# A change to a kernel

A Trainium2 kernel in raw Bass. Each change is traced through the code before it is run; then its result is given, and at the end why.

## The inputs

The reference program's inputs, by name, type and shape:

~~~text
L0_attn_values: float32 [8, 256, 128]
L0_attn_input_weights: float32 [128, 128]
L0_attn_output_weight: float32 [128, 128]
L0_ffn_centroids: float32 [8, 128]
L0_ffn_ln_g: float32 [8, 128]
L0_ffn_ln_b: float32 [8, 128]
L0_ffn_W1: float32 [8, 128, 512]
L0_ffn_b1: float32 [8, 512]
L0_ffn_W2: float32 [8, 512, 128]
L0_ffn_b2: float32 [8, 128]
~~~

## The kernel

This version passes the check below.

~~~python
import concourse.bass as bass
from concourse import mybir
from contextlib import ExitStack
ATTN_STD = (1.0, 2.0, 4.0, 8.0)
ATTN_OFFSET = (-1.0, -2.0, -4.0, -8.0)
def attention_moe_block(nc, x_d, wi_d, wo_d, cent_d, lng_d, lnb_d, w1_d, b1_d, w2_d, b2_d, toep_d, out_d):
    fp32, bf16, f16, i32 = mybir.dt.float32, mybir.dt.bfloat16, mybir.dt.float16, mybir.dt.int32
    u32 = mybir.dt.uint32
    ALU, ACT, AX = mybir.AluOpType, mybir.ActivationFunctionType, mybir.AxisListType
    P = 128
    B, L, D = x_d.shape
    E, _, F = w1_d.shape
    T = B * L
    NT = T // P
    FB = F // P
    CAP = NT + E - 1
    NG = len(ATTN_STD)
    HD = D // (2 * NG)
    HALF = NT // 2
    NB = HALF // 2
    EPS = 1e-5
    S = 64.0
    ROW = D + 4
    CE = D + E
    NR = 2 * E + FB * E
    REGION = T + P
    SPARE = CAP - NT
    NOWHERE = 2 * T
    GT = 4
    rows_dram = nc.dram_tensor("expert_rows", [E * REGION + SPARE * P, ROW], fp32, kind="Internal").ap()
    b2_dram = nc.dram_tensor("b2_parts", [3, E, D], bf16, kind="Internal").ap()
    x_view = x_d.rearrange("b l d -> (b l) d").rearrange("(t p) d -> p t d", p=P)
    out_rows = out_d.rearrange("b l d -> (b l) d")
    ctx = ExitStack()
    with ctx:
        def sb(name, shape, dt=fp32):
            return ctx.enter_context(nc.sbuf_tensor(name, shape, dt))
        def sem(name):
            return ctx.enter_context(nc.semaphore(name))
        bank = [ctx.enter_context(nc.psum_tensor(f"bank{i}", [P, 512], fp32)) for i in range(8)]
        ident = sb("ident", [P, P])
        ones_bf = sb("ones_bf", [P, P], bf16)
        before = sb("before", [P, P], bf16)
        tile_no = sb("tile_no", [1, CAP])
        tile_thr = sb("tile_thr", [P, NT])
        first_wt = sb("first_wt", [P, E])
        region0 = sb("region0", [P, E])
        pad = sb("pad", [P, SPARE, ROW])
        ones_e = sb("ones_e", [P, E])
        eps_t = sb("eps_t", [P, 4])
        cent = sb("cent", [E, D])
        small = sb("small", [NR, D])
        smallT = sb("smallT", [P, NR])
        centring = sb("centring", [P, CE])
        wi = sb("wi", [P, D])
        wo = sb("wo", [P, D])
        wxc = sb("wxc", [P, CE])
        woc = sb("woc", [P, CE])
        toep = sb("toep", [P, NG, 3 * P])
        w1 = sb("w1", [P, E, F])
        w1s = sb("w1s", [P, E * F])
        w1p = w1s[:, :].bitcast(f16).rearrange("p (e f k c) -> p e f k c", e=E, f=FB, k=2)
        w2 = sb("w2", [P, E * FB * D])
        b1s = sb("b1s", [P, E * FB])
        b2 = sb("b2", [E, D])
        b2r = sb("b2r", [E, 2, D])
        b2e = sb("b2e", [E, 3, D], bf16)
        b2p = sb("b2p", [3, 2 * E * F], bf16)
        ones3 = sb("ones3", [3, P], bf16)
        gS = sb("gS", [P, E])
        x = sb("x", [P, NT, D])
        xT = sb("xT", [P, NT, P])
        v = sb("v", [P, NT, D])
        xc = sb("xc", [P, NT, E])
        att = sb("att", [P, 4, NB, D])
        attT = sb("attT", [P, 4, NB, P])
        st1 = sb("st1", [P, NT, 6])
        mv1 = sb("mv1", [P, NT, 2])
        rs1 = sb("rs1", [P, NT])
        sq_junk = sb("sq_junk", [P, D])
        sq_junk2 = sb("sq_junk2", [P, D])
        ssq2 = sb("ssq2", [P, NT])
        ssq = sb("ssq", [P, NT])
        rso = sb("rso", [P, NT])
        x1 = sb("x1", [P, NT, ROW])
        ocr = sb("ocr", [P, NT, E])
        lg = sb("lg", [P, NT, E])
        colsum = sb("colsum", [P, 1])
        csum = sb("csum", [E, 1])
        mx = sb("mx", [P, NT])
        key = sb("key", [P, NT, E])
        hot = sb("hot", [P, 4, 2 * GT + 1, E], bf16)
        base = sb("base", [P, 5, E])
        posf = sb("posf", [P, NT, E])
        pos = sb("pos", [P, NT], i32)
        free_i = sb("free_i", [1, E], i32)
        count = sb("count", [1, E])
        cmpt = sb("cmpt", [1, E, NT])
        ntile = sb("ntile", [1, E])
        tend = sb("tend", [1, E])
        skip = sb("skip", [1, E])
        past = sb("past", [1, CAP, E])
        jump = sb("jump", [1, CAP, E])
        ef = sb("ef", [1, CAP])
        rf = sb("rf", [1, CAP])
        etab = sb("etab", [1, CAP], i32)
        rtab = sb("rtab", [1, CAP], i32)
        xg = sb("xg", [P, CAP, ROW])
        xn = sb("xn", [P, 3, D])
        xh = sb("xh", [P, 2, P], f16)
        xl = sb("xl", [P, 2, P], f16)
        h = sb("h", [P, 3, FB, P])
        z = sb("z", [P, 2, D])
        st3 = sb("st3", [P, 2, 6])
        mv3 = sb("mv3", [P, 2, 2])
        sd3 = sb("sd3", [P, 2])
        rs3 = sb("rs3", [P, 2])
        nm3 = sb("nm3", [P, 2])
        zn = sb("zn", [P, 2, D])
        o = sb("o", [P, CAP, D])
        l_cent, l_small, l_wi, l_wo, l_toep = sem("l_cent"), sem("l_small"), sem("l_wi"), sem("l_wo"), sem("l_toep")
        l_x = [sem(f"l_x{q}") for q in range(4)]
        l_w1 = [sem(f"l_w1{q}") for q in range(2)]
        l_w2, l_b2 = sem("l_w2"), sem("l_b2")
        c_pool, c_dve, c_pad, p_b2, s_b2, l_b2p = (sem("c_pool"), sem("c_dve"), sem("c_pad"), sem("p_b2"), sem("s_b2"),
                                                   sem("l_b2p"))
        p_cent, p_wi, p_T, p_w, p_wo, p_woc, p_smallT = (sem("p_cent"), sem("p_wi"), sem("p_T"), sem("p_w"), sem("p_wo"),
                                                        sem("p_woc"), sem("p_smallT"))
        p_gS, p_w1h, p_w1l, p_b1, p_b1s = (sem("p_gS"), sem("p_w1h"), sem("p_w1l"),
                                                  sem("p_b1"), sem("p_b1s"))
        a_mean, a_st, a_var, a_sd, a_rs = sem("a_mean"), sem("a_st"), sem("a_var"), sem("a_sd"), sem("a_rs")
        a_T, a_Te, a_v, a_ve, a_c, a_ce = (sem("a_T"), sem("a_Te"), sem("a_v"), sem("a_ve"), sem("a_c"), sem("a_ce"))
        a_o, a_sq, a_osd, a_ors, a_x1, a_oc, a_oe = (sem("a_o"), sem("a_sq"), sem("a_osd"), sem("a_ors"),
                                                     sem("a_x1"), sem("a_oc"), sem("a_oe"))
        a_var2, a_sd2, a_row, a_lg = sem("a_var2"), sem("a_sd2"), sem("a_row"), sem("a_lg")
        s_rows, s_pad = sem("s_rows"), sem("s_pad")
        r_key, r_place, r_dve, r_hot, r_rank, r_pos, r_free, r_tab = (sem("r_key"), sem("r_place"), sem("r_dve"), sem("r_hot"), sem("r_rank"), sem("r_pos"),
                                                     sem("r_free"), sem("r_tab"))
        g_x = [sem(f"g_x{i}") for i in range(2)]
        s_out = sem("s_out")
        e_xn, e_xT, e_xh, e_xl, e_h1a, e_h1b, e_ha, e_hb = (
            sem("e_xn"), sem("e_xT"), sem("e_xh"), sem("e_xl"), sem("e_h1a"), sem("e_h1b"),
            sem("e_ha"), sem("e_hb"))
        e_nm = sem("e_nm")
        e_y, e_z, e_st, e_var, e_sd, e_rs, e_zn, e_o = (sem("e_y"), sem("e_z"), sem("e_st"), sem("e_var"),
                                                       sem("e_sd"), sem("e_rs"), sem("e_zn"), sem("e_o"))
        bT = [bank[0], bank[1]]
        bV = [bank[2], bank[3]]
        bC = [bank[4], bank[5]]
        bO = [bank[6], bank[7], bank[2], bank[3]]
        def pair(b):
            return b[:, 0:2 * CE].rearrange("p (t c) -> p t c", c=CE)
        rank = bank[0][:, 0:(GT + 1) * E].rearrange("p (t e) -> p t e", e=E)
        b1_ps = bank[4][:, 0:E * FB]
        psX = [bank[0], bank[1]]
        psHa = [bank[2], bank[3]]
        psHb = [bank[4], bank[5]]
        psY = [bank[6], bank[7]]
        def otiles(n):
            hf, qb, bp = n // 4, (n // 2) % 2, n % 2
            t0 = HALF * hf + qb + 4 * bp
            return t0, t0 + 2
        def gtiles(gr):
            t0 = HALF * (gr // 2) + gr % 2
            return slice(t0, t0 + 7, 2)
        def table_values(table, engine, largest):
            return nc.values_load_multi_w_load_instructions(
                table[0:1, :], engines=(engine,), min_val=0, max_val=largest,
                skip_runtime_bounds_check_because="sums of counts of at most T tokens, cut at the last expert")[1]
        def of_expert(weights, width, offset, first, size):
            last = 4 * (E - 1) * width + first + size
            return weights[:, :].bitcast(mybir.dt.uint8)[:, first:last][:, bass.ds(offset, size)]
        def pad_experts(queue, experts):
            queue.wait_ge(c_pad, 2)
            queue.wait_ge(r_free, 1)
            for e in experts:
                row = queue.value_load(free_i[0:1, e:e + 1], min_val=e * REGION, max_val=e * REGION + T)
                queue.dma_start(rows_dram[bass.ds(row, P), :], pad[:, 0, :]).then_inc(s_pad, 16)
        block = ctx.enter_context(nc.Block())
        @block.sync
        def _(sp):
            def load_x(q):
                sp.dma_start(x[:, 4 * q:4 * q + 4, :], x_view[:, 4 * q:4 * q + 4, :]).then_inc(l_x[q], 16)
            load_x(0)
            sp.dma_start(wi[:, :], wi_d).then_inc(l_wi, 16)
            load_x(1)
            sp.dma_start(toep[:, :, :], toep_d.rearrange("p (g c) -> p g c", g=NG)).then_inc(l_toep, 16)
            load_x(2)
            sp.dma_start(small[0:E, :], lng_d).then_inc(l_small, 16)
            sp.dma_start(small[E:2 * E, :], lnb_d).then_inc(l_small, 16)
            sp.dma_start(small[2 * E:NR, :], b1_d.rearrange("e (f p) -> (e f) p", p=P)).then_inc(l_small, 16)
            load_x(3)
            sp.dma_start(b2[:, :], b2_d).then_inc(l_b2, 16)
            for q in range(2):
                sp.dma_start(w1[:, 4 * q:4 * q + 4, :], w1_d[4 * q:4 * q + 4].rearrange("e d f -> d e f"))\
                    .then_inc(l_w1[q], 16)
            sp.dma_start(w2[:, :].rearrange("p (e f d) -> p e f d", e=E, f=FB),
                         w2_d.rearrange("e (f p) d -> p e f d", p=P)).then_inc(l_w2, 16)
            sp.wait_ge(p_b2, 5)
            sp.dma_start(b2_dram.rearrange("k e d -> e k d"), b2e[:, :, :]).then_inc(s_b2, 16)
            sp.wait_ge(s_b2, 16)
            sp.dma_start(b2p[:, :].rearrange("k (e c) -> k e c", e=E)[:, :, 0:D], b2_dram).then_inc(l_b2p, 16)
            sp.wait_ge(c_pad, 2)
            sp.dma_start(rows_dram[E * REGION:E * REGION + SPARE * P, :].rearrange("(s p) c -> p s c", p=P),
                         pad[:, :, :]).then_inc(s_pad, 16)
            pad_experts(sp, range(0, E // 2))
            sp.wait_ge(r_tab, 2)
            first_row = table_values(rtab, mybir.EngineType.SP, E * REGION + SPARE * P - P)
            sp.wait_ge(s_rows, 16 * NT)
            sp.wait_ge(s_pad, 16 * (E + 1))
            for j in range(CAP):
                if j >= 2:
                    sp.wait_ge(g_x[j % 2], 16 * (j // 2))
                sp.dma_start(xg[:, j, :], rows_dram[bass.ds(first_row[j], P), :]).then_inc(g_x[j % 2], 16)
        @block.gpsimd
        def _(pool):
            g = nc.gpsimd
            g.memset(ident[:, :], 0.0).then_inc(c_pool, 1)
            g.memset(before[:, :], 1.0).then_inc(c_pool, 1)
            pool.wait_ge(c_pool, 2)
            g.affine_select(out=ident[:, :], in_=ident[:, :], compare_op=ALU.not_equal, fill=1.0, base=0,
                            pattern=[[-1, P]], channel_multiplier=1).then_inc(c_pool, 1)
            g.affine_select(out=before[:, :], in_=before[:, :], compare_op=ALU.is_gt, fill=0.0, base=0,
                            pattern=[[1, P]], channel_multiplier=-1).then_inc(c_pool, 1)
            g.iota(tile_no[:, :], pattern=[[1, CAP]], base=0, channel_multiplier=0,
                   allow_small_or_imprecise_dtypes=True).then_inc(c_pool, 1)
            g.iota(tile_thr[:, :], pattern=[[P, NT]], base=0, channel_multiplier=0,
                   allow_small_or_imprecise_dtypes=True).then_inc(c_pool, 1)
            g.iota(first_wt[:, :], pattern=[[-1, E]], base=E, channel_multiplier=0,
                   allow_small_or_imprecise_dtypes=True).then_inc(c_pool, 1)
            g.iota(region0[:, :], pattern=[[REGION, E]], base=0, channel_multiplier=0,
                   allow_small_or_imprecise_dtypes=True).then_inc(c_pool, 1)
            g.iota(x1[:, :, ROW - 1].bitcast(i32), pattern=[[P, NT]], base=0, channel_multiplier=1)\
                .then_inc(c_pool, 1)
            g.memset(pad[:, :, 0:ROW - 1], 0.0).then_inc(c_pad, 1)
            g.iota(pad[:, :, ROW - 1].bitcast(i32), pattern=[[0, SPARE]], base=NOWHERE, channel_multiplier=0)\
                .then_inc(c_pad, 1)
            pool.wait_ge(l_b2, 16)
            g.tensor_scalar(b2r[:, 0, :], b2[:, :], S, 1.0, ALU.mult, ALU.mult).then_inc(p_b2, 1)
            pool.wait_ge(p_b2, 1)
            g.tensor_copy(b2e[:, 0, :], b2r[:, 0, :]).then_inc(p_b2, 1)
            pool.wait_ge(p_b2, 2)
            g.tensor_tensor(b2r[:, 1, :], b2r[:, 0, :], b2e[:, 0, :], ALU.subtract).then_inc(p_b2, 1)
            pool.wait_ge(p_b2, 3)
            g.tensor_copy(b2e[:, 1, :], b2r[:, 1, :]).then_inc(p_b2, 1)
            pool.wait_ge(p_b2, 4)
            g.tensor_tensor(b2e[:, 2, :], b2r[:, 1, :], b2e[:, 1, :], ALU.subtract).then_inc(p_b2, 1)
            for gr in range(4):
                pool.wait_ge(a_mean, 4)
                pool.wait_ge(a_row, gr + 1)
                pool.wait_ge(r_pos, gr + 1)
                for k, t in enumerate(range(NT)[gtiles(gr)]):
                    g.indirect_dma_start(
                        out=rows_dram, out_offset=bass.IndirectOffsetOnAxis(
                            ap=pos[:, 4 * gr + k:4 * gr + k + 1].bitcast(u32), axis=0),
                        in_=x1[:, t, :], in_offset=None).then_inc(s_rows, 16)
            for j in range(CAP):
                pool.wait_ge(e_zn, j + 1)
                g.tensor_tensor(o[:, j, :], zn[:, j % 2, :], xg[:, j, 0:D], ALU.add).then_inc(e_o, 1)
                pool.wait_ge(e_o, j + 1)
                g.indirect_dma_start(out=out_rows, out_offset=bass.IndirectOffsetOnAxis(
                                         ap=xg[:, j, ROW - 1:ROW].bitcast(u32), axis=0),
                                     in_=o[:, j, :], in_offset=None, bounds_check=T - 1, oob_is_err=False)\
                    .then_inc(s_out, 16)
            pool.wait_ge(s_out, 16 * CAP)
        @block.scalar
        def _(act):
            s = nc.scalar
            act.dma_start(cent[:, :], cent_d).then_inc(l_cent, 16)
            act.dma_start(wo[:, :], wo_d).then_inc(l_wo, 16)
            act.wait_ge(c_dve, 4)
            s.activation(sq_junk[:, 0:1], eps_t[:, 0:1], ACT.Sqrt, bias=eps_t[:, 0:1])
            def evac_T(n):
                dst = xT[:, 4 * n:4 * n + 4, :] if n < 4 else attT[:, n - 4, :, :]
                act.wait_ge(a_T, n + 1)
                s.activation(dst, bT[n % 2][:, :].rearrange("p (t c) -> p t c", c=P), ACT.Copy).then_inc(a_Te, 1)
            def sd_1(q):
                act.wait_ge(a_var, 4 * q + 4)
                s.activation(rs1[:, 4 * q:4 * q + 4], mv1[:, 4 * q:4 * q + 4, 1], ACT.Sqrt, bias=eps_t[:, 0:1])\
                    .then_inc(a_sd, 1)
            def evac_C(c):
                act.wait_ge(a_c, c + 1)
                s.activation(att[:, c, :, :], bC[c % 2][:, :].rearrange("p (b d) -> p b d", d=D), ACT.Copy)\
                    .then_inc(a_ce, 1)
            def o_stats(n):
                act.wait_ge(a_o, n + 1)
                for k, t in enumerate(otiles(n)):
                    if 2 * n + k:
                        act.wait_ge(a_sq, 2 * n + k)
                    s.activation(sq_junk[:, :], pair(bO[n % 4])[:, k, 0:D], ACT.Square, accum_out=ssq[:, t:t + 1])\
                        .then_inc(a_sq, 1)
                t0, t1 = otiles(n)
                act.wait_ge(a_sq, 2 * n + 2)
                s.activation(rso[:, t0:t1 + 1:2], ssq[:, t0:t1 + 1:2], ACT.Sqrt, bias=eps_t[:, 0:1], scale=1.0 / D)\
                    .then_inc(a_osd, 1)
            def x1_var(n):
                act.wait_ge(a_x1, 2 * n + 2)
                for k, t in enumerate(otiles(n)):
                    if 2 * n + k:
                        act.wait_ge(a_var2, 2 * n + k)
                    s.activation(sq_junk2[:, :], x1[:, t, 0:D], ACT.Square, bias=mv1[:, t, 0:1], scale=-1.0,
                                 accum_out=ssq2[:, t:t + 1]).then_inc(a_var2, 1)
            def sd_2(gr):
                t0 = HALF * (gr // 2) + gr % 2
                act.wait_ge(a_var2, 4 * gr + 4)
                var = ssq2[:, t0:t0 + 7:2]
                s.activation(x1[:, t0:t0 + 7:2, D + 2], var, ACT.Sqrt, bias=eps_t[:, 1:2], scale=1.0 / (D * S ** 2))\
                    .then_inc(a_sd2, 1)
                s.activation(x1[:, t0:t0 + 7:2, D + 1], var, ACT.Sqrt, bias=eps_t[:, 2:3], scale=(1.0 + EPS) / D)\
                    .then_inc(a_sd2, 1)
            def w1_high(e):
                act.wait_ge(l_w1[e // 4], 16)
                act.wait_ge(p_gS, 1)
                s.activation(w1p[:, e, :, 0, :], w1[:, e, :].rearrange("p (f c) -> p f c", f=FB), ACT.Copy, scale=gS[:, e:e + 1])\
                    .then_inc(p_w1h, 1)
            evac_T(0)
            sd_1(0)
            evac_T(1)
            sd_1(1)
            evac_T(2)
            sd_1(2)
            evac_T(3)
            sd_1(3)
            for e in range(2):
                w1_high(e)
            evac_C(0)
            for e in range(2, 4):
                w1_high(e)
            evac_C(1)
            w1_high(4)
            evac_T(4)
            evac_T(5)
            o_stats(0)
            o_stats(1)
            w1_high(5)
            x1_var(0)
            x1_var(1)
            sd_2(0)
            evac_C(2)
            o_stats(2)
            o_stats(3)
            evac_C(3)
            evac_T(6)
            x1_var(2)
            x1_var(3)
            sd_2(1)
            evac_T(7)
            for n in range(4, 8):
                o_stats(n)
                if n in (5, 7):
                    x1_var(n - 1)
                if n == 5:
                    x1_var(5)
                    sd_2(2)
            x1_var(7)
            sd_2(3)
            w1_high(6)
            w1_high(7)
            pad_experts(act, range(E // 2, E))
            def high(j):
                act.wait_ge(e_xT, j + 1)
                if j >= 2:
                    act.wait_ge(e_h1b, j - 1)
                s.activation(xh[:, j % 2, :], psX[j % 2][:, 0:P], ACT.Copy).then_inc(e_xh, 1)
            def hidden_a(j):
                act.wait_ge(e_h1a, j + 1)
                if j >= 3:
                    act.wait_ge(e_y, j - 2)
                for f in range(3):
                    last = s.activation(h[:, j % 3, f, :], psHa[j % 2][:, f * P:(f + 1) * P], ACT.Relu,
                                        bias=b1s[:, bass.ds(expert[j] * FB + f, 1)])
                last.then_inc(e_ha, 1)
            def sd_3(j):
                act.wait_ge(e_var, j + 1)
                s.activation(sd3[:, j % 2:j % 2 + 1], mv3[:, j % 2, 1:2], ACT.Sqrt, bias=eps_t[:, 3:4])\
                    .then_inc(e_sd, 1)
            def normalised(j):
                act.wait_ge(e_nm, j + 1)
                if j >= 2:
                    act.wait_ge(e_o, j - 1)
                s.activation(zn[:, j % 2, :], z[:, j % 2, :], ACT.Identity, scale=rs3[:, j % 2:j % 2 + 1],
                             bias=nm3[:, j % 2:j % 2 + 1]).then_inc(e_zn, 1)
            act.wait_ge(r_tab, 1)
            expert = table_values(etab, mybir.EngineType.Activation, E - 1)
            act.wait_ge(p_b1s, 1)
            high(0)
            for j in range(CAP + 4):
                if 1 <= j <= CAP:
                    hidden_a(j - 1)
                if j + 1 < CAP:
                    high(j + 1)
                if 4 <= j:
                    normalised(j - 4)
                if 3 <= j < CAP + 3:
                    sd_3(j - 3)
        @block.vector
        def _(dve):
            d = nc.vector
            for k, value in enumerate((EPS, EPS / S ** 2, EPS ** 2, EPS * S ** 2)):
                d.memset(eps_t[:, k:k + 1], value).then_inc(c_dve, 1)
            d.memset(ones3[:, :], 1.0).then_inc(c_dve, 1)
            d.memset(ones_bf[:, :], 1.0).then_inc(c_dve, 1)
            d.memset(ones_e[:, :], 1.0).then_inc(c_dve, 1)
            d.memset(hot[:, :, :], 0.0).then_inc(c_dve, 1)
            def x_rstd(q):
                dve.wait_ge(a_sd, q + 1)
                d.reciprocal(rs1[:, 4 * q:4 * q + 4], rs1[:, 4 * q:4 * q + 4]).then_inc(a_rs, 1)
                dve.wait_ge(a_var, 4 * q + 4)
                d.tensor_copy(x1[:, 4 * q:4 * q + 4, D], mv1[:, 4 * q:4 * q + 4, 0]).then_inc(a_mean, 1)
            def x_stat(t):
                if t % 4 == 0:
                    dve.wait_ge(l_x[t // 4], 16)
                d.bn_stats(st1[:, t, :], x[:, t, :]).then_inc(a_st, 1)
            def x_var(q):
                for t in range(4 * q, 4 * q + 4):
                    dve.wait_ge(a_st, t + 1)
                    d.bn_aggr(mv1[:, t, :], st1[:, t, :]).then_inc(a_var, 1)
            dve.wait_ge(l_cent, 16)
            d.reduce_sum(csum[:, :], cent[:, :], AX.X).then_inc(p_cent, 1)
            x_stat(0)
            dve.wait_ge(p_cent, 1)
            d.tensor_scalar(csum[:, :], csum[:, :], -1.0 / D, None, ALU.mult).then_inc(p_cent, 1)
            x_stat(1)
            dve.wait_ge(p_cent, 2)
            d.tensor_scalar(cent[:, :], cent[:, :], csum[:, 0:1], None, ALU.add).then_inc(p_cent, 1)
            dve.wait_ge(l_wi, 16)
            d.reduce_sum(colsum[:, :], wi[:, :], AX.X).then_inc(p_wi, 1)
            x_stat(2)
            dve.wait_ge(p_wi, 1)
            d.tensor_scalar(colsum[:, :], colsum[:, :], -1.0 / D, None, ALU.mult).then_inc(p_wi, 1)
            x_stat(3)
            dve.wait_ge(p_wi, 2)
            d.tensor_scalar(wi[:, :], wi[:, :], colsum[:, 0:1], None, ALU.add).then_inc(p_wi, 1)
            dve.wait_ge(c_pool, 3)
            d.tensor_scalar(centring[:, 0:D], ident[:, :], -1.0 / D, None, ALU.add).then_inc(p_wo, 1)
            dve.wait_ge(p_T, 1)
            d.tensor_copy(wxc[:, D:CE], bank[7][:, 0:E]).then_inc(p_w, 1)
            d.tensor_copy(centring[:, D:CE], bank[7][:, 0:E]).then_inc(p_wo, 1)
            dve.wait_ge(p_T, 2)
            d.tensor_copy(wxc[:, 0:D], bank[6][:, 0:P]).then_inc(p_w, 1)
            def other_parameters():
                dve.wait_ge(p_T, 3)
                d.tensor_copy(woc[:, :], bank[5][:, 0:CE]).then_inc(p_woc, 1)
                dve.wait_ge(p_T, 4)
                d.tensor_copy(smallT[:, :], bank[4][:, 0:NR]).then_inc(p_smallT, 1)
                dve.wait_ge(p_smallT, 1)
                d.tensor_scalar(gS[:, :], smallT[:, 0:E], S, None, ALU.mult).then_inc(p_gS, 1)
            def values(n):
                dve.wait_ge(a_v, n + 1)
                t0 = 2 * n
                if n % 2 == 0:
                    dve.wait_ge(a_rs, n // 2 + 1)
                src = pair(bV[n % 2])
                d.tensor_tensor(v[:, t0:t0 + 2, :], src[:, :, 0:D],
                                rs1[:, t0:t0 + 2].unsqueeze(2).broadcast_to([P, 2, D]), ALU.mult)
                d.tensor_copy(xc[:, t0:t0 + 2, :], src[:, :, D:CE]).then_inc(a_ve, 1)
            def row_rstd(gr):
                t0 = HALF * (gr // 2) + gr % 2
                dve.wait_ge(a_sd2, 2 * gr + 2)
                d.reciprocal(x1[:, t0:t0 + 7:2, D + 1:D + 3], x1[:, t0:t0 + 7:2, D + 1:D + 3]).then_inc(a_row, 1)
            def over_e(a):
                return a.unsqueeze(2).broadcast_to([P, GT, E])
            def over_t(a):
                return a.unsqueeze(1).broadcast_to([P, GT, E])
            def choose(gr, step):
                logit, k, m = lg[:, gtiles(gr), :], key[:, 4 * gr:4 * gr + 4, :], mx[:, 4 * gr:4 * gr + 4]
                if step:
                    dve.wait_ge(r_key, 4 * gr + step)
                if step == 0:
                    dve.wait_ge(a_lg, 2 * gr + 2)
                    d.reduce_max(m, logit, AX.X).then_inc(r_key, 1)
                elif step == 1:
                    d.tensor_tensor(k, logit, over_e(m), ALU.is_equal).then_inc(r_key, 1)
                elif step == 2:
                    d.tensor_tensor(k, k, over_t(first_wt[:, :]), ALU.mult).then_inc(r_key, 1)
                elif step == 3:
                    d.reduce_max(m, k, AX.X).then_inc(r_key, 1)
                else:
                    d.tensor_tensor(hot[:, gr, GT:2 * GT, :], k, over_e(m), ALU.is_equal).then_inc(r_hot, 1)
            def place(gr, step):
                f, m = posf[:, 4 * gr:4 * gr + 4, :], mx[:, 4 * gr:4 * gr + 4]
                if step >= 2:
                    dve.wait_ge(r_place, 4 * gr + step)
                if step == 0:
                    dve.wait_ge(r_rank, gr + 1)
                    if gr:
                        dve.wait_ge(r_place, 4 * gr - 2)
                    d.tensor_tensor(f, rank[:, 0:GT, :], over_t(base[:, gr, :]), ALU.add).then_inc(r_place, 1)
                elif step == 1:
                    d.tensor_tensor(base[:, gr + 1, :], rank[:, GT, :], base[:, gr, :], ALU.add).then_inc(r_place, 1)
                elif step == 2:
                    d.tensor_tensor(f, f, hot[:, gr, GT:2 * GT, :], ALU.mult).then_inc(r_place, 1)
                elif step == 3:
                    d.reduce_sum(m, f, AX.X).then_inc(r_place, 1)
                else:
                    d.tensor_copy(pos[:, 4 * gr:4 * gr + 4], m).then_inc(r_pos, 1)
            def no_route(step):
                pass
            def residual(n, route):
                t0, t1 = otiles(n)
                two = slice(t0, t1 + 1, 2)
                dve.wait_ge(a_osd, n + 1)
                d.reciprocal(rso[:, two], rso[:, two]).then_inc(a_ors, 1)
                route(0)
                dve.wait_ge(a_ors, n + 1)
                src = pair(bO[n % 4])
                route(1)
                d.tensor_tensor(ocr[:, two, :], src[:, :, D:CE], rso[:, two].unsqueeze(2).broadcast_to([P, 2, E]),
                                ALU.mult).then_inc(a_oe, 1)
                for k, t in enumerate((t0, t1)):
                    d.scalar_tensor_tensor(x1[:, t, 0:D], src[:, k, 0:D], rso[:, t:t + 1], x[:, t, :],
                                           ALU.mult, ALU.add).then_inc(a_x1, 1)
                    route(2 + k)
                dve.wait_ge(a_oe, n + 1)
                d.tensor_tensor(lg[:, two, :], ocr[:, two, :], xc[:, two, :], ALU.add).then_inc(a_lg, 1)
                route(4)
            def x_stats(q):
                for t in range(4 * q, 4 * q + 4):
                    x_stat(t)
                x_var(q)
            def w1_low(e):
                dve.wait_ge(p_w1h, e + 1)
                d.scalar_tensor_tensor(w1p[:, e, :, 1, :], w1[:, e, :].rearrange("p (f c) -> p f c", f=FB),
                                       gS[:, e:e + 1], w1p[:, e, :, 0, :], ALU.mult, ALU.subtract).then_inc(p_w1l, 1)
            x_var(0)
            x_stats(1)
            x_rstd(0)
            values(0)
            values(1)
            x_rstd(1)
            values(2)
            values(3)
            other_parameters()
            x_stats(2)
            x_stats(3)
            x_rstd(2)
            x_rstd(3)
            dve.wait_ge(p_gS, 1)
            w1_low(0)
            w1_low(1)
            for n in range(4, 8):
                values(n)
            w1_low(2)
            w1_low(3)
            dve.wait_ge(c_pool, 9)
            dve.wait_ge(c_dve, 8)
            d.tensor_copy(base[:, 0, :], region0[:, :]).then_inc(r_dve, 1)
            dve.wait_ge(r_dve, 1)
            residual(0, no_route)
            residual(1, no_route)
            for step in range(5):
                choose(0, step)
            row_rstd(0)
            for step in range(5):
                place(0, step)
            residual(2, no_route)
            residual(3, no_route)
            for step in range(5):
                choose(1, step)
            row_rstd(1)
            for step in range(5):
                place(1, step)
            residual(4, no_route)
            residual(5, no_route)
            for step in range(5):
                choose(2, step)
            row_rstd(2)
            residual(6, lambda step: place(2, step))
            residual(7, no_route)
            for step in range(5):
                choose(3, step)
            row_rstd(3)
            for step in range(5):
                place(3, step)
            links = [1]
            def link(ins):
                links[0] += 1
                ins.then_inc(r_dve, 1)
                dve.wait_ge(r_dve, links[0])
            d.tensor_copy(free_i[:, :], base[0:1, 4, :]).then_inc(r_free, 1)
            link(d.tensor_tensor(count[:, :], base[0:1, 4, :], region0[0:1, :], ALU.subtract))
            link(d.tensor_tensor(cmpt[:, :, :], count[:, :].unsqueeze(2).broadcast_to([1, E, NT]),
                                 tile_thr[0:1, :].unsqueeze(1).broadcast_to([1, E, NT]), ALU.is_gt))
            link(d.reduce_sum(ntile[:, :], cmpt[:, :, :], AX.X))
            link(d.tensor_tensor_scan(tend[:, :], ones_e[0:1, :], ntile[:, :], 0.0, ALU.mult, ALU.add))
            link(d.tensor_tensor(past[:, :, :], tend[:, :].unsqueeze(1).broadcast_to([1, CAP, E]),
                                 tile_no[:, :].unsqueeze(2).broadcast_to([1, CAP, E]), ALU.is_le))
            link(d.reduce_sum(ef[:, :], past[:, :, :], AX.X))
            d.tensor_scalar(etab[:, :], ef[:, :], float(E - 1), None, ALU.min).then_inc(r_tab, 1)
            link(d.tensor_scalar(skip[:, :], ntile[:, :], -float(P), float(REGION), ALU.mult, ALU.add))
            link(d.tensor_tensor(jump[:, :, :], past[:, :, :], skip[:, :].unsqueeze(1).broadcast_to([1, CAP, E]),
                                 ALU.mult))
            link(d.reduce_sum(rf[:, :], jump[:, :, :], AX.X))
            d.scalar_tensor_tensor(rtab[:, :], tile_no[:, :], float(P), rf[:, :], ALU.mult, ALU.add)\
                .then_inc(r_tab, 1)
            for e in range(4, E):
                w1_low(e)
            dve.wait_ge(p_b1, E)
            link(d.tensor_tensor(b1s[:, :], b1_ps, smallT[:, 2 * E:NR], ALU.add))
            d.tensor_scalar(b1s[:, :], b1s[:, :], S, None, ALU.mult).then_inc(p_b1s, 1)
            def norm(j):
                dve.wait_ge(g_x[j % 2], 16 * (j // 2 + 1))
                if j >= 3:
                    dve.wait_ge(e_xT, j - 2)
                d.tensor_scalar(xn[:, j % 3, :], xg[:, j, 0:D], xg[:, j, D:D + 1], xg[:, j, D + 1:D + 2],
                                ALU.subtract, ALU.mult).then_inc(e_xn, 1)
            def low(j):
                dve.wait_ge(e_xh, j + 1)
                d.tensor_tensor(xl[:, j % 2, :], psX[j % 2][:, 0:P], xh[:, j % 2, :], ALU.subtract)\
                    .then_inc(e_xl, 1)
            def hidden_b(j):
                dve.wait_ge(e_h1b, j + 1)
                if j >= 3:
                    dve.wait_ge(e_y, j - 2)
                d.tensor_scalar(h[:, j % 3, 3, :], psHb[j % 2][:, 0:P], b1s[:, bass.ds(expert[j] * FB + 3, 1)], 0.0,
                                ALU.add, ALU.max).then_inc(e_hb, 1)
            def output_sum(j):
                dve.wait_ge(e_y, j + 1)
                if j >= 2:
                    dve.wait_ge(e_zn, j - 1)
                d.scalar_tensor_tensor(z[:, j % 2, :], xg[:, j, 0:D], xg[:, j, D + 2:D + 3], psY[j % 2][:, 0:D],
                                       ALU.mult, ALU.add).then_inc(e_z, 1)
            def output_stats(j):
                dve.wait_ge(e_z, j + 1)
                d.bn_stats(st3[:, j % 2, :], z[:, j % 2, :]).then_inc(e_st, 1)
            def output_var(j):
                dve.wait_ge(e_st, j + 1)
                d.bn_aggr(mv3[:, j % 2, :], st3[:, j % 2, :]).then_inc(e_var, 1)
            def output_rstd(j):
                dve.wait_ge(e_sd, j + 1)
                d.reciprocal(rs3[:, j % 2:j % 2 + 1], sd3[:, j % 2:j % 2 + 1]).then_inc(e_rs, 1)
            def output_shift(j):
                dve.wait_ge(e_rs, j + 1)
                d.tensor_scalar(nm3[:, j % 2:j % 2 + 1], mv3[:, j % 2, 0:1], rs3[:, j % 2:j % 2 + 1], -1.0,
                                ALU.mult, ALU.mult).then_inc(e_nm, 1)
            dve.wait_ge(r_tab, 1)
            expert = table_values(etab, mybir.EngineType.DVE, E - 1)
            norm(0)
            norm(1)
            low(0)
            for j in range(CAP + 4):
                if j >= 4:
                    output_rstd(j - 4)
                if 3 <= j < CAP + 3:
                    output_sum(j - 3)
                if j >= 4:
                    output_shift(j - 4)
                if j + 2 < CAP:
                    norm(j + 2)
                if 3 <= j < CAP + 3:
                    output_stats(j - 3)
                if 1 <= j <= CAP:
                    hidden_b(j - 1)
                if 3 <= j < CAP + 3:
                    output_var(j - 3)
                if j + 1 < CAP:
                    low(j + 1)
        @block.tensor
        def _(pe):
            t_ = nc.tensor
            def transposes(n, src, done):
                if n >= 2:
                    pe.wait_ge(a_Te, n - 1)
                for k in range(4):
                    last = t_.transpose(bT[n % 2][:, k * P:(k + 1) * P], src[k], ident[:, :])
                last.then_inc(done, 1)
            def x_T(q):
                pe.wait_ge(l_x[q], 16)
                transposes(q, [x[:, 4 * q + k, :] for k in range(4)], a_T)
            def att_T(n):
                pe.wait_ge(a_ce, n - 3)
                transposes(n, [att[:, n - 4, k, :] for k in range(4)], a_T)
            def project_x(n):
                if n % 2 == 0:
                    pe.wait_ge(a_Te, n // 2 + 1)
                if n >= 2:
                    pe.wait_ge(a_ve, n - 1)
                for k in range(2):
                    last = t_.matmul(pair(bV[n % 2])[:, k, :], xT[:, 2 * n + k, :], wxc[:, :], start=True, stop=True)
                last.then_inc(a_v, 1)
            def attend(c):
                hf, qb = c // 2, c % 2
                if c >= 1:
                    pe.wait_ge(a_ce, c - 1)
                dst = bC[c % 2][:, :].rearrange("p (b u g i) -> p b u g i", b=NB, u=2, g=NG)
                val = v[:, HALF * hf:HALF * (hf + 1), :].rearrange("p (b k) (u g i) -> p k b u g i", k=2, u=2, g=NG)
                for g in range(NG):
                    for kb in range(2):
                        off = P * (1 - kb + qb)
                        last = t_.matmul(dst[:, :, :, g, :], toep[:, g, off:off + P], val[:, kb, :, :, g, :],
                                         start=(kb == 0), stop=(kb == 1))
                last.then_inc(a_c, 1)
            def project_o(n):
                if n % 2 == 0:
                    pe.wait_ge(a_Te, n // 2 + 5)
                if n >= 4:
                    pe.wait_ge(a_x1, 2 * (n - 3))
                    pe.wait_ge(a_oe, n - 3)
                elif n >= 2:
                    pe.wait_ge(a_ve, 8)
                for k in range(2):
                    last = t_.matmul(pair(bO[n % 4])[:, k, :], attT[:, n // 2, 2 * (n % 2) + k, :], woc[:, :],
                                     start=True, stop=True)
                last.then_inc(a_o, 1)
            def ln_b_w1(e):
                if e == 0:
                    pe.wait_ge(a_ce, 4)
                    pe.wait_ge(p_smallT, 1)
                pe.wait_ge(l_w1[e // 4], 16)
                for f in range(FB):
                    last = t_.matmul(b1_ps[:, e * FB + f:e * FB + f + 1], w1[:, e, f * P:(f + 1) * P],
                                     smallT[:, E + e:E + e + 1], start=True, stop=True)
                last.then_inc(p_b1, 1)
            pe.wait_ge(c_pool, 3)
            x_T(0)
            pe.wait_ge(p_cent, 3)
            t_.transpose(bank[7][:, 0:E], cent[:, :], ident[0:E, 0:E]).then_inc(p_T, 1)
            pe.wait_ge(p_wi, 3)
            t_.transpose(bank[6][:, 0:P], wi[:, :], ident[:, :]).then_inc(p_T, 1)
            x_T(1)
            pe.wait_ge(p_wo, 2)
            pe.wait_ge(l_wo, 16)
            t_.matmul(bank[5][:, 0:CE], wo[:, :], centring[:, :], start=True, stop=True).then_inc(p_T, 1)
            pe.wait_ge(p_w, 2)
            for n in range(4):
                project_x(n)
            pe.wait_ge(l_small, 48)
            t_.transpose(bank[4][:, 0:NR], small[:, :], ident[0:NR, 0:NR]).then_inc(p_T, 1)
            x_T(2)
            x_T(3)
            pe.wait_ge(l_toep, 16)
            pe.wait_ge(a_ve, 4)
            pe.wait_ge(p_woc, 1)
            pe.wait_ge(p_smallT, 1)
            attend(0)
            attend(1)
            for n in range(4, 8):
                project_x(n)
            att_T(4)
            att_T(5)
            def ranks(gr):
                pe.wait_ge(r_hot, gr + 1)
                if gr:
                    pe.wait_ge(r_pos, gr)
                    pe.wait_ge(a_Te, 7)
                else:
                    pe.wait_ge(c_pool, 4)
                    pe.wait_ge(c_dve, 8)
                for k in range(GT, 0, -1):
                    t_.matmul(rank[:, :, :], ones_bf[:, :], hot[:, gr, GT - k:2 * GT + 1 - k, :],
                              start=(k == GT), stop=False)
                t_.matmul(rank[:, :, :], before[:, :], hot[:, gr, GT:2 * GT + 1, :], start=False, stop=True)\
                    .then_inc(r_rank, 1)
            for n in range(4):
                project_o(n)
            pe.wait_ge(a_ve, 8)
            attend(2)
            ranks(0)
            attend(3)
            pe.wait_ge(r_place, 2)
            att_T(6)
            att_T(7)
            for n in range(4, 8):
                project_o(n)
                if n == 4:
                    ranks(1)
                    ln_b_w1(0)
            ln_b_w1(1)
            ranks(2)
            ln_b_w1(2)
            ranks(3)
            for e in range(3, E):
                ln_b_w1(e)
            def input_T(j):
                pe.wait_ge(e_xn, j + 1)
                if j >= 2:
                    pe.wait_ge(e_xl, j - 1)
                t_.transpose(psX[j % 2][:, 0:P], xn[:, j % 3, :], ident[:, :]).then_inc(e_xT, 1)
            def up(j):
                pe.wait_ge(e_xl, j + 1)
                if j >= 2:
                    pe.wait_ge(e_ha, j - 1)
                    pe.wait_ge(e_hb, j - 1)
                for f in range(FB):
                    dst = (psHa[j % 2][:, f * P:(f + 1) * P] if f < 3 else psHb[j % 2][:, 0:P])
                    w_high = of_expert(w1s, F, offset[j % 3], 4 * f * P, 2 * P).bitcast(f16)
                    w_low = of_expert(w1s, F, offset[j % 3], 4 * f * P + 2 * P, 2 * P).bitcast(f16)
                    t_.matmul(dst, w_high, xh[:, j % 2, :], start=True, stop=False)
                    t_.matmul(dst, w_high, xl[:, j % 2, :], start=False, stop=False)
                    last = t_.matmul(dst, w_low, xh[:, j % 2, :], start=False, stop=True)
                    if f >= 2:
                        last.then_inc((e_h1a, e_h1b)[f - 2], 1)
            def bias(j):
                if j >= 2:
                    pe.wait_ge(e_z, j - 1)
                t_.matmul(psY[j % 2][:, 0:D], ones3[:, :], of_expert(b2p, F, offset[j % 3], 0, 2 * D).bitcast(bf16),
                          start=True, stop=False)
            def down(j):
                y = psY[j % 2][:, 0:D]
                if j >= CAP - 2:
                    pe.wait_ge(e_ha, j + 1)
                    pe.wait_ge(e_hb, j + 1)
                for f in range(FB):
                    w_block = of_expert(w2, FB * D, offset[j % 3], 4 * f * D, 4 * D).bitcast(fp32)
                    last = t_.matmul(y, h[:, j % 3, f, :], w_block, start=False, stop=(f == FB - 1))
                last.then_inc(e_y, 1)
            pe.wait_ge(r_tab, 1)
            expert = table_values(etab, mybir.EngineType.PE, E - 1)
            pe.wait_ge(p_w1l, E)
            pe.wait_ge(l_w2, 16)
            pe.wait_ge(l_b2p, 16)
            offset = [None] * 3
            input_T(0)
            for j in range(CAP + 2):
                if j + 1 < CAP:
                    input_T(j + 1)
                if j >= 2:
                    bias(j - 2)
                if j < CAP:
                    offset[j % 3] = pe.snap(expert[j] * (4 * F))
                    up(j)
                if j >= 2:
                    down(j - 2)
_INS = ['L0_attn_values', 'L0_attn_input_weights', 'L0_attn_output_weight', 'L0_ffn_centroids', 'L0_ffn_ln_g',
        'L0_ffn_ln_b', 'L0_ffn_W1', 'L0_ffn_b1', 'L0_ffn_W2', 'L0_ffn_b2']
def toeplitz_table(np):
    dist = (np.arange(128)[:, None] - np.arange(384)[None, :] + 128).astype(np.float32)
    parts = []
    for std, off in zip(ATTN_STD, ATTN_OFFSET):
        std, off = np.float32(std), np.float32(off)
        norm = np.float32(1.0 / (float(std) * np.sqrt(2.0 * np.pi)))
        parts.append(norm * np.exp(np.float32(-0.5) * ((dist - off) / std) ** 2))
    return np.stack(parts, 1).reshape(128, -1).astype(np.float32)
def kernel(**inputs):
    import numpy as _np
    import concourse.bacc as _bacc
    from concourse import mybir as _mybir
    from concourse.bass_utils import run_bass_kernel_spmd as _run
    nc = _bacc.Bacc("TRN2", target_bir_lowering=False, num_devices=1)
    arrays, args = {}, []
    for name in _INS:
        a = _np.ascontiguousarray(inputs[name])
        arrays[f"in_{name}_dram"] = a
        args.append(nc.dram_tensor(f"in_{name}_dram", a.shape, _mybir.dt.from_np(a.dtype), kind="ExternalInput").ap())
    table = toeplitz_table(_np)
    arrays["in_toeplitz_dram"] = table
    args.append(nc.dram_tensor("in_toeplitz_dram", table.shape, _mybir.dt.float32, kind="ExternalInput").ap())
    shape = inputs['L0_attn_values'].shape
    args.append(nc.dram_tensor("out_0_dram", shape, _mybir.dt.float32, kind="ExternalOutput").ap())
    attention_moe_block(nc, *args)
    r = _run(nc, [arrays], core_ids=[0])
    return r.results[0]["out_0_dram"]
~~~

## The check

Each version is built for the chip and then run in the instruction-level simulator with its race detector on. The run must end, and the outputs must be finite and agree with the reference within bounds. A version can fail by a data race, a semaphore race, a deadlock, NaN or inf, wrong values, a read of memory that it has not written, or a refusal by the build. The simulator fills memory that was never written with NaN and refuses most reads of bytes that still belong to an earlier tile.

## Change 1, to the kernel above

~~~diff
--- before.py
+++ after.py
@@ -26,6 +26,7 @@
     REGION = T + P
     SPARE = CAP - NT
     NOWHERE = 2 * T
+    LAST = 3
     GT = 4
     rows_dram = nc.dram_tensor("expert_rows", [E * REGION + SPARE * P, ROW], fp32, kind="Internal").ap()
     b2_dram = nc.dram_tensor("b2_parts", [3, E, D], bf16, kind="Internal").ap()
@@ -255,8 +256,9 @@
                             ap=pos[:, 4 * gr + k:4 * gr + k + 1].bitcast(u32), axis=0),
                         in_=x1[:, t, :], in_offset=None).then_inc(s_rows, 16)
             for j in range(CAP):
-                pool.wait_ge(e_zn, j + 1)
-                g.tensor_tensor(o[:, j, :], zn[:, j % 2, :], xg[:, j, 0:D], ALU.add).then_inc(e_o, 1)
+                if j < CAP - LAST:
+                    pool.wait_ge(e_zn, j + 1)
+                    g.tensor_tensor(o[:, j, :], zn[:, j % 2, :], xg[:, j, 0:D], ALU.add).then_inc(e_o, 1)
                 pool.wait_ge(e_o, j + 1)
                 g.indirect_dma_start(out=out_rows, out_offset=bass.IndirectOffsetOnAxis(
                                          ap=xg[:, j, ROW - 1:ROW].bitcast(u32), axis=0),
@@ -638,13 +640,20 @@
             norm(0)
             norm(1)
             low(0)
+            def output(j):
+                dve.wait_ge(e_zn, j + 1)
+                d.tensor_tensor(o[:, j, :], zn[:, j % 2, :], xg[:, j, 0:D], ALU.add).then_inc(e_o, 1)
             for j in range(CAP + 4):
+                if j == CAP + 2:
+                    output_sum(j - 3)
                 if j >= 4:
                     output_rstd(j - 4)
-                if 3 <= j < CAP + 3:
+                if 3 <= j < CAP + 2:
                     output_sum(j - 3)
                 if j >= 4:
                     output_shift(j - 4)
+                if j - 5 >= CAP - LAST:
+                    output(j - 5)
                 if j + 2 < CAP:
                     norm(j + 2)
                 if 3 <= j < CAP + 3:
@@ -655,6 +664,7 @@
                     output_var(j - 3)
                 if j + 1 < CAP:
                     low(j + 1)
+            output(CAP - 1)
         @block.tensor
         def _(pe):
             t_ = nc.tensor
~~~

### Trace

1. The diff, hunk by hunk.
 - Hunk 1 adds the constant `LAST = 3`.
 - Hunk 2 (Pool): the `e_zn` wait and the add into `o[:, j, :]` with its `e_o` increment run only for `j < CAP - LAST`. The `e_o` wait and the scatter stay for all j.
 - Hunk 3 (Vector): it adds `output(j)`, which waits `e_zn`, reads `zn[:, j % 2, :]` and `xg[:, j, 0:D]`, writes `o[:, j, :]` and increments `e_o`. `output_sum(CAP - 1)` moves ahead of `output_rstd` at `j == CAP + 2`, and `output(j - 5)` is called after `output_shift`.
 - Hunk 4 calls `output(CAP - 1)` after the loop.

2. Sizes. Four x loads of four tiles give NT = 16. The w1 loads of 4 experts times 2 give E = 8. CAP = 16 + 8 - 1 = 23. `CAP - LAST` = 20, so Pool adds tiles 0..19 and Vector adds 20, 21 and 22. In the loop, `j - 5 >= 20` holds at j = 25 and 26, giving `output(20)` and `output(21)`. The trailing call gives `output(22)`. Each tile is added exactly once.

3. Is `output_sum` still called once per tile? The range `3 <= j < CAP + 2` covers j = 3..24, tiles 0..21. At j = 25 the new first line does tile 22. The stats and variance calls keep `j < CAP + 3`, so tile 22 gets them at j = 25, after its sum. Counts of `e_z`, `e_st` and `e_var` still end at 23.

4. Can the new order deadlock?
 - At j = 24, Vector does `output_rstd(20)`, `output_sum(21)`, `output_shift(20)`, stats and var of 21. Scalar at j = 24 does `normalised(20)` (`e_nm` >= 21, `e_o` >= 19), then `sd_3(21)` (`e_var` >= 22). All are supplied.
 - At j = 25, `output_sum(22)` waits `e_y` >= 23 and `e_zn` >= 21. The second comes from `normalised(20)`. The first comes from `down(22)` at PE trip 24, whose `bias(22)` needs `e_z` >= 21, reached by `output_sum(20)` at j = 23. `output_rstd(21)` waits `e_sd` >= 22, given by Scalar's j = 24. `output(20)` waits `e_zn` >= 21.
 - Scalar at j = 25: `normalised(21)` waits `e_nm` >= 22 (Vector's `output_shift(21)`, before `output(20)`) and `e_o` >= 20. Then `sd_3(22)` waits `e_var` >= 23, reached at the end of Vector's j = 25.
 - At j = 26: `output_rstd(22)`, `output_shift(22)`, then `output(21)` on `e_zn` >= 22. Scalar's `normalised(22)` needs `e_nm` >= 23 and `e_o` >= 21. The trailing `output(22)` needs `e_zn` >= 23. No cycle exists.

5. Operands of the new add. `zn`, `xg` and `o` are fp32 SBUF tiles starting at partition 0, so the Vector engine may take them and both inputs start in one quadrant. `xg[:, j, :]` landed before `norm(j)`, which waited `g_x`. `zn` is covered by the `e_zn` wait. `o[:, j, :]` has a slot per tile. The scatter of tiles 20..22 reads `xg[:, j, ROW - 1:ROW]`; its landing precedes through Vector's `g_x` wait and `e_o`, provided the `e_o` wait really names Vector's add. That condition is tested next.

6. Who increments `e_o`? Pool supplies 20 increments, `output` on Vector supplies 3. Two engines now feed one counter, and its waits are at intermediate values, unlike `s_pad`, which is filled from two queues but awaited only at its full total of 16 * (E + 1). Question: is Vector's first increment ordered after Pool's twentieth?

7. Vector's `output(20)` has only `dve.wait_ge(e_zn, j + 1)`, i.e. `e_zn` >= 21. That comes from `normalised(20)`, which waited `act.wait_ge(e_o, j - 1)`, i.e. `e_o` >= 19. Nineteen increments are those of Pool's adds 0..18. Pool's add(19) waits `e_zn` >= 20 and is the twentieth. Nothing in the chain of `output(20)` waits for it: `output_sum(22)` asks `e_zn` >= 21, `output_rstd(21)` leads to `sd_3(21)` and `normalised(20)`, both again behind `e_o` >= 19 at most. So Pool's add(19) and Vector's add(20) are unordered, and so are their increments.

8. What follows for the waits? Pool, after issuing add(19), does `pool.wait_ge(e_o, 20)`. With 19 Pool increments present, the twentieth may be Pool's own or Vector's from `output(20)`. If Vector's arrives first, the scatter of `o[:, 19, :]` can be issued while add(19) is in flight. The wait therefore can be met by different increments.

9. A second wait shares the fault. Scalar's `normalised(21)` waits `e_o` >= 20 before overwriting `zn[:, 1, :]`, which Pool's add(19) reads. Vector's increment can satisfy it, leaving the write and read unordered. In the old code `e_o` >= 20 meant Pool's adds 0..19 alone.

10. Do later values repair the count? `e_o` >= 21 in `normalised(22)` and in Pool's wait for tile 20 needs either all 20 Pool increments plus one of Vector's, or 19 plus two. `output(21)` needs `e_zn` >= 22, behind the already ambiguous `e_o` >= 20, so it gives no firm order either. In simulated time Pool may well finish add(19) first, since it needs an earlier `zn`, and the values would then be right. That is timing, not an edge, and a race detector looks at edges.

11. Weighing. Deadlock, operands, coverage and first reads close. The fault is the shared `e_o`: unordered increments from Pool and Vector that can meet the wait for 20, present on every schedule as a missing order. The data races on `o[:, 19, :]` and `zn[:, 1, :]` derive from it and would need Vector's increment to come early. The forecast is a semaphore race report, with a data race as the second possibility.

Verdict before the run: it fails with a semaphore race (chance of passing: 8 in 100).

### Result

The version failed with a semaphore race.

~~~text
SemaphoreRace: DVE (I-2497) increments semaphore 182:e_o from 20 to 21 and is not ordered after Pool (I-519)'s wait for it >= 20, which can be met by Pool (I-516) (incremented it to 20) and also by this update: on hardware the wait may pass after either.
~~~

## Trying a fix

Step 7 found it, step 8 names the wait: DVE (I-2497) is `output(20)`'s increment from 20 to 21, Pool (I-519) the wait for 20, Pool (I-516) add(19)'s increment. The repair must order `output(20)` after all twenty Pool increments.

~~~diff
--- before.py
+++ after.py
@@ -643,4 +643,5 @@
             def output(j):
                 dve.wait_ge(e_zn, j + 1)
+                dve.wait_ge(e_o, j)
                 d.tensor_tensor(o[:, j, :], zn[:, j % 2, :], xg[:, j, 0:D], ALU.add).then_inc(e_o, 1)
             for j in range(CAP + 4):
~~~

`output(20)` now waits for `e_o` >= 20, which only Pool's adds 0..19 can supply, so its increment follows those that Pool's and Scalar's waits for 20 count. `output(21)` and `output(22)` wait for 21 and 22 and keep the chain. Pool's add(19) needs only `e_zn` >= 20, from `normalised(19)`, so no cycle appears. Totals stay at 23. The remaining risk is a second fault in the moved `output_sum(22)`, whose `e_zn` >= 21 wait already covers `z[:, 0, :]`. Chance of passing: 93 in 100.

The patched version passed the check.

The run confirms that the patched version ends with right values and no race; it was not run on a chip. The patch cures the fault, but `output(20)` can no longer overlap Pool's add(19). The try's "The repair must order `output(20)`" is too strong: a counter fed by Vector alone would also do by the rule, if Pool's waits for tiles 20 to 22 and Scalar's wait in `normalised(22)` moved to it. The waits for 21 and 22 count Vector's own latest increments; no run tested whether they are needed.

## Why change 1 failed

The deciding rule comes from the race check: an increment that a wait for at least a count did not count, but that could meet it instead, must be ordered after that wait, or after the increments that the wait counted. Before the change only Pool's adds raised `e_o`, and Pool waited for each increment before it went on to the next.

A chip can be harmed. The Trainium skill's overview says the engines are independent and synchronize only through semaphores, so an early Vector increment would let Scalar's `normalised(21)` overwrite `zn[:, 1, :]` while Pool's add(19) still reads it.

The trace in hindsight. The forecast of the trace was right, and steps 6 to 8 decided it; they hold. Step 10's guess that Pool "may well finish add(19) first" agrees with the run, where Pool's increment came before Vector's.

Step 9's second exposure, `normalised(21)` overwriting `zn[:, 1, :]` after `e_o` at 20, is not named by the message. In the patched version that wait is unchanged, but Vector can no longer supply the twentieth increment. Step 4's finding of no cycle is supported by the patched version, which keeps the changed order of Vector's calls, adds a wait, and still ends.

To carry over. When part of a loop's work moves to another engine but keeps incrementing the same semaphore, check every wait at an intermediate count: each new increment must be ordered after the waits it could otherwise satisfy, or after the increments that those waits count.
